# A change to a kernel

A Trainium2 kernel in raw Bass. Each change is traced through the code before it is run; then its result is given, and at the end why.

## The inputs

From the reference program:

~~~python
kernel_name = 'mk_flamingo_gated_d1_seqx_r4_b667d5'
~~~

The reference program's inputs, by name, type and shape:

~~~text
x: float32 [4, 512, 256]
ctx_1024: float32 [4, 1601, 256]
itok_BxS_0_511: int32 [4, 512]
g_xattn: float32 [1]
g_ffn: float32 [1]
L0_xattn_Wq: float32 [256, 256]
L0_xattn_Wkv: float32 [512, 256]
L0_xattn_Wo: float32 [256, 256]
L0_ffn_gate_w: float32 [8, 256]
L0_ffn_w1: float32 [8, 256, 1024]
L0_ffn_b1: float32 [8, 1024]
L0_ffn_w2: float32 [8, 1024, 256]
L0_ffn_b2: float32 [8, 256]
~~~

## The kernel

This version passes the check below. Parts that the changes do not touch are left out, as marked.

~~~python
from contextlib import ExitStack, nullcontext
import concourse.bass as bass
from concourse import mybir
P = 128
F32 = mybir.dt.float32
F16 = mybir.dt.float16
BF16 = mybir.dt.bfloat16
I32 = mybir.dt.int32
U8 = mybir.dt.uint8
U32 = mybir.dt.uint32
ALU = mybir.AluOpType
ACT = mybir.ActivationFunctionType
AX_X = mybir.AxisListType.X
HEADS, WIN, TOP_K = 16, 4, 2
EPS = 1e-5
MASKED = -3.0e38
X_SCALE, W_SCALE, H_SCALE = 64.0, 64.0, 4.0
W_UNSCALE = 1.0 / (H_SCALE * W_SCALE) / W_SCALE
def flamingo_layer(nc, x, ctx_in, seg, g_xattn, g_ffn, Wq, Wkv, Wo, gate_w, w1, b1, w2, b2, out):
    B, S, D = x.shape
    CTX = ctx_in.shape[1]
    E, _, F = w1.shape
    T = B * S // P
    TPB = S // P
    HD = D // HEADS
    KC = D // P
    FC = F // P
    NT = T * TOP_K + E - 1
    FULL = T * TOP_K
    LAST_LOOPED = (FULL - 3) // 4 * 4
    N_TOK = B * S
    CHUNKS = CTX // P
    UNITS = 4 * E
    UC = KC * F // 2
    assert TPB == 4 and KC == 2 and FC == 8 and T == 16 and UNITS == 2 * T and D == 256
    xd = nc.dram_tensor("tokens_split", (N_TOK + P, 2 * D), F16).ap()
    acc = nc.dram_tensor("rows_sum", (N_TOK + P, D), F32).ap()
    kvd = nc.dram_tensor("keys_values", (B * CTX, 2 * D), F32).ap()
# ... lines 39 to 48 left out
    with ExitStack() as ctx:
        def sb(name, shape, dt):
            return ctx.enter_context(nc.sbuf_tensor(name, shape, dt))
        def sem(name):
            return ctx.enter_context(nc.semaphore(name))
# ... lines 54 to 59 left out
        WqT = sb("WqT", [P, KC, D], F32)
# ... lines 61 to 66 left out
        gates = sb("gates", [P, 2], F32)
        tanh_g = sb("tanh_g", [P, 2], F32)
# ... lines 69 to 76 left out
        before = sb("before", [P, P], F16)
# ... lines 78 to 125 left out
        col_val = kv3[:, :, :, :].rearrange("p a b c -> p (a b c)").bitcast(F16)[:, 0:2 * T * 3 * NT]\
            .rearrange("p (n i q) -> p n i q", i=3, q=NT)
        b2_rows = [w[:, i, :] for w in (WqT, WoT) for i in range(2)]
        flat_x2T = x2T[:, :, :].rearrange("p k c -> p (k c)")
        flat_aT = aT[:, :, :].rearrange("p k c -> p (k c)")
        spare = seg16[:, :].bitcast(F32)
        def over(i, *dims, spare=spare):
            names = " ".join("abc"[:len(dims)])
            n = 1
            for d in dims:
                n *= d
            return spare[:, i:i + n].rearrange(f"p ({names}) -> p {names}", **dict(zip("abc", dims)))
# ... lines 138 to 147 left out
        r_tot = over(512, E, T)
        r_go = sb("r_go", [P, E, T], F32)
        r_inc = over(640, E, T)
        r_exc = over(768, E, T)
        r_ni = sb("r_ni", [P, E], I32)
        r_ti = sb("r_ti", [P, E], I32)
        r_tf = sb("r_tf", [P, E], F32)
        r_one = sb("r_one", [P, E], F32)
        r_end = sb("r_end", [P, E], F32)
        r_start = sb("r_start", [P, E], F32)
        r_base = over(896, T, E)
        r_tmp = over(0, T, E, spare=xn[:, :])
        r_slot = over(0, 2, T, spare=flat_aT)
        r_si = over(32, 2, T, spare=flat_aT).bitcast(I32)
        r_qi = over(64, 2, T, spare=flat_aT).bitcast(I32)
        r_ri = over(96, 2, T, spare=flat_aT).bitcast(I32)
        r_pair = flat_aT[:, 128:192].bitcast(F16).rearrange("p (v n) -> p v n", v=4)
        r_w = sb("r_w", [P, 2, T], F32)
        r_comb = over(128, T, E, spare=xn[:, :])
        r_combT = last_places[0:E, :].bitcast(F32).rearrange("e (t p) -> e t p", p=P)
        pad_row = sb("pad_row", [P, 1], F32)
        l_w = flat_x2T[:, 3 * NT:4 * NT]
        l_empty = flat_x2T[:, 0 * NT:1 * NT]
        l_idx = flat_x2T[:, 1 * NT:2 * NT]
        slot_row = sb("slot_row", [P, NT], I32)
        slot_w = sb("slot_w", [P, NT], F32)
        l_cmp = over(0, NT, E, spare=kv_rest[0])
        l_e = flat_x2T[:, 2 * NT:3 * NT]
        tile_e = sb("tile_e", [P, NT], I32)
        tiles_i = sb("tiles_i", [P, 1], I32)
        gcol = sb("gcol", [P, 2, 1], I32)
        scol = sb("scol", [P, 2, 1], I32)
        sel0_16 = sel0.bitcast(F16)
        xg = [sel0_16[:, 512 * i:512 * i + 512] for i in range(2)]
        xT = [sel0_16[:, 1024 + 512 * i:1536 + 512 * i].rearrange("p (a c) -> p a c", a=4) for i in range(2)]
        y_sb = [sel0[:, 1024 + 256 * i:1280 + 256 * i] for i in range(2)]
        h32 = [sel1[:, 1024 * i:1024 * i + 1024] for i in range(2)]
        kv16 = kv_words.bitcast(F16)
        h_hi = [kv16[:, 1024 * i:1024 * i + 1024] for i in range(2)]
        h_lo = [kv16[:, 2048 + 1024 * i:3072 + 1024 * i] for i in range(2)]
        ps = ctx.enter_context(nc.psum_tensor("ps", [P, 8, 512], F32))
        ps_t = ps[:, 0, :]
        ps_q = ps[:, 1, :]
        ps_sel = ps[:, 2:6, :]
        ps_a = ps[:, 6, :]
        ps_o = ps[:, 7, :]
        ps_ctxT = [ps_t, ps_q, ps_o, ps_a]
        b2_bank = [ps_a, ps_t, ps_sel[:, 0, :], ps_sel[:, 1, :]]
        ps_x16 = ps[:, 0, :].bitcast(F16)
        ps_h = [ps[:, 1:3, :].rearrange("p a c -> p (a c)"), ps[:, 3:5, :].rearrange("p a c -> p (a c)")]
        ps_y = [ps[:, 5, :], ps[:, 6, :]]
        names = """unused x_in0 x_in1 x_in2 x_in3 seg_in wraw_in small_in ctx_in w_in0 w_in1 w_in2 w_in3 consts cast_consts
            seg_cast seg_f segt_ps seg_ps seg_all setup seg_flag gates_t ps_wT ps_small wT small_T ctxT_ps ctxT_sb
            kv_ps kv_hi kv_r kv_mid kv_done
            g_ctx g_ctxT_ps g_ctxT g_kv_ps g_kv g_stored g_col g_rows
            stats1 aggr1 var1 rstd1_ok xn_ok xnT_ps xnT_ok q_ps hot_ok sel_ps sel_ok
            kprod scored masked topped shifted exped summed inverted prob_ok v_ok aT_ps aT_ok o_ps
            x1_ok stats2 aggr2 var2_ok rstd2_ok x2_ok x2hi_ok xsplit_ok xd_out0 xd_out1 x2T_ps x2T_ok logit_ps logit_ok
            w_scaled w_hi_ok0 w_hi_ok1 w_lo_ok0 w_lo_ok1 zero_out
            rt rt_exp rt_ps list_ps combT_ps combT_ok b2_ps b2_rows_ok acc_ok acc_out
            gcol_ok scol_ok gathered0 gathered1 xT_ps xT_ok h_ps silu_ok hhi_ok hlo_ok y_ps y_ok scattered out_done""".split()
        s = {n: sem(n) for n in names}
        block = ctx.enter_context(nc.Block())
        def wait(eng, name, value):
            if not isinstance(value, int) or value > 0:
                eng.wait_ge(s[name], value)
        def wait_apart(eng, name, value):
            wait(eng, name, value)
            if not isinstance(value, int):
                eng.sem_inc(s["unused"], 1)
        def half_count(t, parity):
            return 8 * (t - parity) + 16
        def attention_steps(eng, step, lead, lag):
            def fixed(t):
                step(t, t % 4, lambda d: 0 <= t + d < T)
            for t in range(-lead, 4):
                fixed(t)
            with eng.Fori(1, 3) as b:
                for k in range(4):
                    step(b * 4 + k, k, lambda d: True)
            for t in range(12, T + lag):
                fixed(t)
        def expert_steps(eng, step, lead, lag):
            def fixed(q):
                step(q, q % 4, lambda d: 0 <= q + d < NT)
            for q in range(-lead, 4):
                fixed(q)
            with eng.Fori(1, LAST_LOOPED // 4) as i:
                for k in range(4):
                    step(i * 4 + k, k, lambda d: True)
            for q in range(LAST_LOOPED, NT + lag):
                fixed(q)
        def tile_count(eng):
            return eng.value_load(tiles_i[0:1, 0:1], min_val=FULL, max_val=NT)
        def filled(eng, tiles, q):
            return eng.If(tiles > q) if isinstance(q, int) and q >= FULL else nullcontext()
        def at(v):
            return slice(v, v + 1) if isinstance(v, int) else bass.ds(v, 1)
        def tile_of(ap, v):
            return ap[:, at(v), :].rearrange("p o c -> p (o c)")
        def spread_mid(ap, n):
            return ap.rearrange("p (o c) -> p o c", o=1).to_broadcast([P, n, ap.shape[1]])
        def raw(u):
            return w_parts[:, at(u + 2), :, :].rearrange("p o a c -> p (o a c)").bitcast(F32)
        def part_of(u, a):
            return w_parts[:, at(u), a, :].rearrange("p o c -> p (o c)")
        def flag(eng):
            eng.wait_ge(s["seg_flag"], 1)
            return eng.value_load(general_i[0:1, 0:1], min_val=0, max_val=1)
        @block.sync
        def _(sp):
# ... lines 259 to 267 left out
            def chunk(n, row):
                sp.dma_start(ctx_g, ctx_rows[bass.ds(row, P), :]).then_inc(s["g_ctx"], 16)
                sp.wait_ge(s["g_kv"], n + 1)
                sp.dma_start(kvd[bass.ds(row, P), :], kv_g).then_inc(s["g_stored"], 16)
                wait_apart(sp, "g_stored", n * 16 + 16)
            def weights_in(t, k):
                e = t // 2 if isinstance(t, int) else (t - k) // 2 + k // 2
                if k % 2 == 0:
                    src = w1_v[at(e), :, :, :].rearrange("o p k f -> p (o k) f")
                    shape = dict(k=KC)
                else:
                    src = w2_v[at(e), :, :, :].rearrange("o p c n -> p (o c) n")
                    shape = dict(k=FC)
                places = slice(2 * t + 2, 2 * t + 4) if isinstance(t, int) else bass.ds(t * 2 + 2, 2)
                dst = w_parts[:, places, :, :].rearrange("p u a c -> p (u a c)").bitcast(F32)\
                    .rearrange("p (k n) -> p k n", **shape)
                sp.dma_start(dst, src).then_inc(s[f"w_in{k}"], 16)
# ... lines 285 to 296 left out
            def step(t, k, live):
                if live(4):
                    wait_apart(sp, f"w_in{k}", (t - k) * 4 + 16)
                    weights_in(t + 4, k)
                if live(-2):
                    wait_apart(sp, "xsplit_ok", t - 1)
                    sp.dma_start(xd_v[at(t - 2), :, :].rearrange("o p d -> p (o d)"),
                                 xsplit[:, k % 2, :]).then_inc(s[f"xd_out{k % 2}"], 16)
            attention_steps(sp, step, 0, 2)
# ... lines 306 to 310 left out
            tiles = tile_count(sp)
            wait_apart(sp, "scattered", tiles * 16)
            sp.dma_start(out_rows, acc[0:N_TOK, :]).then_inc(s["out_done"], 16)
            sp.wait_ge(s["out_done"], 16)
            for n in range(2):
                sp.wait_ge(s[f"xd_out{n}"], 16 * T // 2)
            sp.wait_ge(s["zero_out"], 32)
        @block.gpsimd
        def _(pool):
# ... lines 320 to 338 left out
            pool.wait_ge(s["aggr1"], T)
            pool.tensor_scalar(rstd1[:, :], mv1[:, :, 1], EPS, None, ALU.add).then_inc(s["var1"], 1)
            pool.wait_ge(s["var1"], 1)
            pool.tensor_tensor(rstd1[:, :], rstd1[:, :], half[:, :], ALU.pow).then_inc(s["rstd1_ok"], 1)
            general = flag(pool)
            def step(t, k, live):
                if live(1):
                    with pool.If(general > 0):
# ... lines 347 to 349 left out
                        for j in range(WIN):
                            pool.tensor_copy(win_col[:, j, :], win_i[:, at(t + 1), j]).then_inc(s["g_col"], 1)
                        wait_apart(pool, "g_col", t * WIN + 2 * WIN)
                        for j in range(WIN):
                            pool.indirect_dma_start(sel[:, (k + 1) % 2, j, :], None, kvd,
                                                    bass.IndirectOffsetOnAxis(win_col[:, j, :], 0))\
                                .then_inc(s["g_rows"], 16)
# ... lines 357 to 364 left out
                if live(0):
                    pool.wait_ge(s["prob_ok"], t + 1)
                    v = sel[:, k % 2, :, D:2 * D].rearrange("p j (h d) -> p j h d", d=HD)
                    pr = prob[:, k % 2, :, :].rearrange("p j (h o) -> p j h o", o=1).to_broadcast([P, WIN, HEADS, HD])
                    pool.tensor_tensor(v, v, pr, ALU.mult).then_inc(s["v_ok"], 1)
                if live(-1):
                    n = (k + 1) % 2
                    wait_apart(pool, "aggr2", t)
                    pool.tensor_scalar(var2[:, :], mv2[:, n, 1:2], EPS, X_SCALE ** -2, ALU.add, ALU.mult).then_inc(s["var2_ok"], 1)
                    pool.wait_ge(s["var2_ok"], t)
                    pool.tensor_tensor(rstd2[:, n, :], var2[:, :], half[:, 0:1], ALU.pow)\
# ... lines 376 to 381 left out
            def add_b2(t):
                pool.wait_ge(s["b2_rows_ok"], t + 1)
                pool.tensor_tensor(xs[:, t, :], b2_rows[t % 4], xs[:, t, :], ALU.add).then_inc(s["acc_ok"], 1)
            for t in range(T):
                add_b2(t)
            for n in range(2):
                pool.wait_ge(s[f"xd_out{n}"], 16 * T // 2)
            pool.wait_ge(s["zero_out"], 32)
            pool.wait_ge(s["rt"], RT_LIST)
            tiles = tile_count(pool)
            def moe(q, k, live):
                if live(3):
                    n = (k + 1) % 2
                    with filled(pool, tiles, q + 3):
                        wait(pool, f"gathered{n}", half_count(q + 1, n))
                        pool.tensor_copy(gcol[:, n, :], slot_row[:, at(q + 3)]).then_inc(s["gcol_ok"], 1)
                        wait(pool, "gcol_ok", q + 4)
                        wait_apart(pool, "xT_ps", q + 2)
                        pool.indirect_dma_start(xg[n], None, xd, bass.IndirectOffsetOnAxis(gcol[:, n, :], 0))\
                            .then_inc(s[f"gathered{n}"], 16)
                if live(-1):
                    n = (k + 1) % 2
                    if isinstance(q, int) and q == 1:
                        pool.wait_ge(s["acc_out"], 16 * B)
                    with filled(pool, tiles, q - 1):
                        wait(pool, "scattered", q * 16 - 16)
                        pool.tensor_copy(scol[:, n, :], slot_row[:, at(q - 1)]).then_inc(s["scol_ok"], 1)
                        wait(pool, "scol_ok", q)
                        wait_apart(pool, "y_ok", q)
                        pool.indirect_dma_start(acc, bass.IndirectOffsetOnAxis(scol[:, n, :], 0), y_sb[n], None,
                                                compute_op=ALU.add).then_inc(s["scattered"], 16)
            expert_steps(pool, moe, 3, 1)
            wait_apart(pool, "scattered", tiles * 16)
        @block.scalar
        def _(act):
            act.dma_start(gates[:, 0:1], g_xattn.rearrange("(o n) -> o n", o=1).to_broadcast([P, 1]))\
                .then_inc(s["small_in"], 16)
            act.dma_start(gates[:, 1:2], g_ffn.rearrange("(o n) -> o n", o=1).to_broadcast([P, 1]))\
                .then_inc(s["small_in"], 16)
            act.dma_start(b1_raw[:, :], b1.rearrange("e (c p) -> (e c) p", p=P)).then_inc(s["small_in"], 16)
            act.dma_start(gate_raw[:, :], gate_w).then_inc(s["small_in"], 16)
            act.dma_start(b2_sb[:, :], b2).then_inc(s["small_in"], 16)
            act.wait_ge(s["small_in"], 80)
            act.activation(tanh_g[:, :], gates[:, :], ACT.Tanh).then_inc(s["gates_t"], 1)
            act.wait_ge(s["seg_ps"], 1)
            act.wait_ge(s["seg_flag"], 1)
            for g in range(4):
                act.activation(seg16[:, 512 * g:512 * g + 512], ps_ctxT[g], ACT.Copy).then_inc(s["seg_all"], 1)
            act.wait_ge(s["ps_wT"], 1)
            act.activation(WqT[:, :, :].rearrange("p k c -> p (k c)"), ps_sel[:, 0, :], ACT.Copy).then_inc(s["wT"], 1)
            act.activation(WkvT[:, 0, :], ps_sel[:, 1, :], ACT.Copy).then_inc(s["wT"], 1)
            act.activation(WkvT[:, 1, :], ps_sel[:, 2, :], ACT.Copy).then_inc(s["wT"], 1)
            act.activation(WoT[:, :, :].rearrange("p k c -> p (k c)"), ps_sel[:, 3, :], ACT.Copy).then_inc(s["wT"], 1)
            act.wait_ge(s["ps_small"], 1)
            act.activation(gateT[:, :, :].rearrange("p k c -> p (k c)"), ps_a[:, 0:KC * E], ACT.Copy)\
                .then_inc(s["small_T"], 1)
            act.activation(b1T[:, :], ps_a[:, 64:64 + E * FC], ACT.Copy).then_inc(s["small_T"], 1)
            for b in range(B):
                act.wait_ge(s["ctxT_ps"], b + 1)
                act.activation(ctxT[b][:, :, :].rearrange("p k c -> p (k c)"), ps_ctxT[b][:, 0:256], ACT.Copy)\
                    .then_inc(s["ctxT_sb"], 1)
            for b in range(B + 1):
                if b < B:
                    act.wait_ge(s["kv_ps"], b + 1)
                    act.activation(kv3[:, 0, b, :], ps_sel[:, b, :], ACT.Copy).then_inc(s["kv_hi"], 1)
                if b > 0:
                    act.wait_ge(s["kv_r"], b)
                    act.activation(kv3[:, 1, b - 1, :], kv_rest[(b - 1) % 2], ACT.Copy).then_inc(s["kv_mid"], 1)
            general = flag(act)
            def chunk(n):
                act.wait_ge(s["g_ctxT_ps"], n + 1)
                act.activation(ctxT_g.rearrange("p k c -> p (k c)"), ps_t[:, 0:256], ACT.Copy).then_inc(s["g_ctxT"], 1)
                act.wait_ge(s["g_kv_ps"], n + 1)
                act.activation(kv_g, ps_sel[:, 0, :], ACT.Copy).then_inc(s["g_kv"], 1)
            with act.If(general > 0):
                with act.Fori(0, B * (CHUNKS + 1)) as n:
                    chunk(n)
            def step(t, k, live):
                if live(1):
                    act.wait_ge(s["xnT_ps"], t + 2)
                    wait(act, "q_ps", t + 1)
                    act.activation(xnT[:, :, :].rearrange("p k c -> p (k c)"), ps_t[:, 0:256], ACT.Copy)\
                        .then_inc(s["xnT_ok"], 1)
                if live(-1):
                    act.wait_ge(s["aT_ps"], t)
                    wait(act, "o_ps", t - 1)
                    act.activation(aT[:, :, :].rearrange("p k c -> p (k c)"), ps_a[:, 0:256], ACT.Copy)\
                        .then_inc(s["aT_ok"], 1)
                if live(0):
                    act.wait_ge(s[f"w_in{k}"], (t - k) * 4 + 16)
                    wait_apart(act, "w_lo_ok0", t)
                    act.activation(part_of(t * 2, 0), raw(t * 2), ACT.Copy, scale=W_SCALE).then_inc(s["w_hi_ok0"], 1)
                if live(-2):
                    act.wait_ge(s["x2T_ps"], t - 1)
# ... lines 476 to 514 left out
            def moe(q, k, live):
                if live(0):
                    n = k % 2
                    with filled(act, tiles, q):
                        e = act.value_load(tile_e[0:1, at(q)], min_val=0, max_val=E - 1)
                        biases = b1T[:, bass.ds(e * FC, FC)]
                        wait(act, "hlo_ok", q * 2 - 2)
                        for c in range(FC):
                            if c % 4 == 0:
                                act.wait_ge(s["h_ps"], q * 2 + (c // 4 + 1))
                            act.activation(h32[n][:, c * P:c * P + P], ps_h[n][:, c * P:c * P + P], ACT.Silu,
                                           bias=biases[:, c:c + 1], scale=1.0 / (X_SCALE * W_SCALE))\
                                .then_inc(s["silu_ok"], 1)
            act.wait_ge(s["rt"], RT_LIST)
            tiles = tile_count(act)
            expert_steps(act, moe, 0, 0)
        @block.tensor
        def _(pe):
            pe.wait_ge(s["consts"], 8)
            pe.wait_ge(s["seg_cast"], 1)
            for g in range(4):
                mm = pe.matmul(ps_ctxT[g], ones16[0:1, :], seg16[0:1, 512 * g:512 * g + 512], start=True, stop=True)
            mm.then_inc(s["seg_ps"], 1)
            pe.wait_ge(s["wraw_in"], 48)
# ... lines 539 to 545 left out
            mm.then_inc(s["ps_wT"], 1)
            pe.wait_ge(s["small_in"], 80)
            pe.wait_ge(s["seg_all"], 4)
            for c in range(KC):
                pe.transpose(ps_a[:, c * E:c * E + E], gate_raw[:, c * P:c * P + P], ident[0:E, 0:E])
            pe.transpose(ps_a[:, 64:64 + E * FC], b1_raw[:, :], ident[0:E * FC, 0:E * FC]).then_inc(s["ps_small"], 1)
            pe.wait_ge(s["seg_f"], 1)
            pe.wait_ge(s["wT"], 4)
# ... lines 554 to 568 left out
            def chunk(n):
                pe.wait_ge(s["g_ctx"], n * 16 + 16)
                for c in range(KC):
                    mm = pe.transpose(ps_t[:, P * c:P * c + P], ctx_g[:, c * P:c * P + P], ident[:, :])
                mm.then_inc(s["g_ctxT_ps"], 1)
                pe.wait_ge(s["g_ctxT"], n + 1)
                for c in range(KC):
                    mm = pe.matmul(ps_sel[:, 0, :], ctxT_g[:, c, :], WkvT[:, c, :], start=(c == 0), stop=(c == KC - 1))
                mm.then_inc(s["g_kv_ps"], 1)
# ... lines 578 to 581 left out
            def step(t, k, live):
# ... lines 583 to 610 left out
                if live(1):
                    with pe.If(general < 1):
                        pe.wait_ge(s["hot_ok"], t + 2)
                        for j in range(WIN):
                            wait(pe, "sel_ok", t * WIN + (j + 1))
                            for m in range(3):
                                if isinstance(t, int):
                                    rows = kv3[:, m, (t + 1) // TPB, :]
                                else:
                                    rows = kv3[:, m, bass.ds(pe_batch[0] + (1 if k == 3 else 0), 1), :]\
                                        .rearrange("p o c -> p (o c)")
                                mm = pe.matmul(ps_sel[:, j, :], onehot[:, (k + 1) % 2, j, :], rows,
# ... lines 623 to 632 left out
                if live(1):
                    pe.wait_ge(s["xnT_ok"], t + 2)
                    wait(pe, "kprod", t + 1)
                    for c in range(KC):
                        mm = pe.matmul(ps_q[:, 0:D], xnT[:, c, :], WqT[:, c, :], start=(c == 0), stop=(c == KC - 1))
                    mm.then_inc(s["q_ps"], 1)
            pe_batch = [None]
            def attention_pe():
                def fixed(t):
                    step(t, t % 4, lambda d: 0 <= t + d < T)
                for t in range(-1, 4):
                    fixed(t)
                with pe.Fori(1, 3) as b:
                    pe_batch[0] = b
                    for k in range(4):
                        step(b * 4 + k, k, lambda d: True)
                for t in range(12, T + 2):
                    fixed(t)
            attention_pe()
            pe.wait_ge(s["rt"], RT_PAIRS)
            m16 = r_m16[:, :, :].rearrange("p t e -> p (t e)")
            pe.matmul(ps_q[:, 0:P], before[:, :], m16, start=True, stop=True)
            pe.matmul(ps_q[:, P:2 * P], ones16[:, :], m16, start=True, stop=True).then_inc(s["rt_ps"], 1)
            pe.wait_ge(s["rt"], RT_COMB)
            for t in range(T):
# ... lines 658 to 660 left out
            def b2_part(t):
                if t < 4:
                    pe.wait_ge(s["combT_ok"], 4)
                wait(pe, "b2_rows_ok", t - 3)
                pe.matmul(b2_bank[t % 4][:, 0:D], r_combT[:, t, :], b2_sb[:, :], start=True, stop=True)\
                    .then_inc(s["b2_ps"], 1)
            for t in range(T):
                b2_part(t)
            for n in range(2 * T):
                if n % T == 0:
                    pe.wait_ge(s["rt"], RT_HOT + n // T)
                mm = pe.matmul(ps_o[:, 0:3 * NT], row_hot[:, n, :],
                               col_val[:, n, :, :].rearrange("p i q -> p (i q)"),
                               start=(n == 0), stop=(n == 2 * T - 1))
            mm.then_inc(s["list_ps"], 1)
            pe.wait_ge(s["w_lo_ok0"], T)
            pe.wait_ge(s["w_lo_ok1"], T)
            pe.wait_ge(s["b2_rows_ok"], T)
            pe.wait_ge(s["rt"], RT_LIST)
            tiles = tile_count(pe)
            expert_of = [pe.alloc_register(f"expert_{n}") for n in range(4)]
            expert_before = {n: pe.alloc_register(f"expert_before_{n}") for n in (3, 0)}
            w_bytes = w_parts[:, :, :, :].rearrange("p u a c -> p (u a c)").bitcast(U8)
            def expert_byte(register):
                return pe.snap(pe.snap(register, min_val=0, max_val=E - 1) * (4 * 2 * UC * 2))
            def weights_at(first, unit, part, column, n):
                return w_bytes[:, bass.ds(first + (((unit * 2 + part) * UC + column) * 2), n * 2)].bitcast(F16)
            def up_chunk(q, n, c, first):
                products = []
                for kc in range(KC):
                    hi = weights_at(first, kc, 0, c * P, P)
                    lo = weights_at(first, kc, 1, c * P, P)
                    products += [(hi, xT[n][:, kc, :]), (hi, xT[n][:, KC + kc, :]), (lo, xT[n][:, kc, :])]
                for i, (w, xx) in enumerate(products):
                    mm = pe.matmul(ps_h[n][:, c * P:c * P + P], w, xx, start=(i == 0), stop=(i == len(products) - 1))
                if c % 4 == 3:
                    mm.then_inc(s["h_ps"], 1)
            def inputs_ready(q):
                wait_apart(pe, "xT_ok", q + 2)
            def down_chunk(q, n, c, first):
                rhi = weights_at(first, KC + c // 4, 0, c % 4 * D, D)
                rlo = weights_at(first, KC + c // 4, 1, c % 4 * D, D)
                hi, lo = h_hi[n][:, c * P:c * P + P], h_lo[n][:, c * P:c * P + P]
                pe.matmul(ps_y[n][:, 0:D], hi, rhi, start=(c == 0), stop=False)
                pe.matmul(ps_y[n][:, 0:D], hi, rlo, start=False, stop=False)
                mm = pe.matmul(ps_y[n][:, 0:D], lo, rhi, start=False, stop=(c == FC - 1))
                if c == FC - 1:
                    mm.then_inc(s["y_ps"], 1)
            def turn(q, n):
                wait(pe, f"gathered{n}", half_count(q, n))
                for h in range(4):
                    mm = pe.transpose(ps_x16[:, h * P:h * P + P], xg[n][:, h * P:h * P + P], ident16[:, :])
                mm.then_inc(s["xT_ps"], 1)
            def moe(q, k, live):
                n = (k + 1) % 2
                up, down = expert_of[(k + 1) % 4], expert_before.get((k - 1) % 4, expert_of[(k - 1) % 4])
                if isinstance(q, int) and q == -1:
                    pe.reg_load(up, tile_e[0:1, 0:1])
                if isinstance(q, int) and q + 1 >= FULL:
                    if live(1):
                        with filled(pe, tiles, q + 1):
                            first = expert_byte(up)
                            inputs_ready(q)
                            for c in range(FC):
                                up_chunk(q + 1, n, c, first)
                    if live(2):
                        with filled(pe, tiles, q + 2):
                            turn(q + 2, n ^ 1)
                    with filled(pe, tiles, q - 1):
                        first = expert_byte(down)
                        pe.wait_ge(s["hlo_ok"], q * 2)
                        for c in range(FC):
                            down_chunk(q - 1, n, c, first)
                else:
                    if live(1):
                        up_first = expert_byte(up)
                        inputs_ready(q)
                    if live(-1):
                        down_first = expert_byte(down)
                    for c in range(FC):
                        if live(1):
                            up_chunk(q + 1, n, c, up_first)
                        if live(-1):
                            down_chunk(q - 1, n, c, down_first)
                        if live(2) and c == FC // 2:
                            with filled(pe, tiles, q + 2):
                                turn(q + 2, n ^ 1)
                if k == 3:
# ... lines 749 to 751 left out
                    if live(2):
                        count = min(4, NT - 2 - q) if isinstance(q, int) else 4
                        some = slice(q + 2, q + 2 + count) if isinstance(q, int) else bass.ds(q + 2, count)
                        pe.reg_load([expert_of[(1 + m) % 4] for m in range(count)], tile_e[0:1, some])
            expert_steps(pe, moe, 2, 1)
        @block.vector
        def _(dve):
# ... lines 759 to 765 left out
            dve.wait_ge(s["cast_consts"], 5)
            v.tensor_scalar(pad_row[:, :], part[:, 0:1], float(N_TOK + 1), None, ALU.add).then_inc(s["cast_consts"], 1)
            dve.wait_ge(s["seg_in"], 32)
            v.tensor_copy(segr[:, :], segr_i[:, :]).then_inc(s["seg_f"], 1)
# ... lines 770 to 772 left out
            dve.wait_ge(s["seg_cast"], 2)
            v.tensor_scalar(general_i[:, :], seg_max[:, :], float(P), None, ALU.is_ge).then_inc(s["seg_flag"], 1)
            for b in range(B):
                dve.wait_ge(s[f"x_in{b}"], 16)
# ... lines 777 to 784 left out
            for j in range(WIN):
                v.tensor_scalar(mask[:, :, j], segt[:, :], float(j), MASKED, ALU.is_lt, ALU.mult)
                v.tensor_scalar(win_f[:, :, j], segt[:, :], float(-j), 0.0, ALU.add, ALU.max).then_inc(s["seg_cast"], 1)
            dve.wait_ge(s["seg_cast"], 3 + WIN)
            for b in range(B):
                last = v.tensor_scalar(win_i[:, TPB * b:TPB * b + TPB, :], win_f[:, TPB * b:TPB * b + TPB, :],
                                       float(CTX - 1), float(b * CTX), ALU.min, ALU.add)
            last.then_inc(s["setup"], 1)
            for b in range(B + 1):
# ... lines 794 to 802 left out
            dve.wait_ge(s["rstd1_ok"], 1)
            dve.wait_ge(s["gates_t"], 1)
            dve.wait_ge(s["seg_all"], 4)
            dve.wait_ge(s["zero_out"], 32)
            general = flag(dve)
            def step(t, k, live):
                c, n = k % 2, (k + 1) % 2
                if live(0):
                    keys = sel[:, c, :, 0:D]
                    dve.wait_ge(s["q_ps"], t + 1)
                    dve.wait_ge(s["sel_ok"], t * WIN + WIN)
                    v.tensor_tensor(keys, keys, spread_mid(ps_q[:, 0:D], WIN), ALU.mult).then_inc(s["kprod"], 1)
                if live(-2):
                    dve.wait_ge(s["rstd2_ok"], t - 1)
                    wait(dve, "x2T_ps", t - 2)
                    wait(dve, "xsplit_ok", t - 2)
                    row = tile_of(xs, t - 2)
                    v.tensor_scalar(x2[:, :], row, mv2[:, c, 0:1], rstd2[:, c, :], ALU.subtract, ALU.mult)\
                        .then_inc(s["x2_ok"], 1)
                if live(0):
# ... lines 823 to 829 left out
                if live(0):
                    dve.wait_ge(s["scored"], t + 1)
                    m = tile_of(mask, t).rearrange("p (j o) -> p j o", o=1).to_broadcast([P, WIN, HEADS])
                    v.tensor_tensor(score[:, c, :, :], score[:, c, :, :], m, ALU.add).then_inc(s["masked"], 1)
                if live(2):
                    wait(dve, "xnT_ps", t + 2)
                    v.tensor_scalar(xn[:, :], tile_of(xs, t + 2), mv1[:, at(t + 2), 0], rstd1[:, at(t + 2)],
                                    ALU.subtract, ALU.mult).then_inc(s["xn_ok"], 1)
                if live(0):
                    dve.wait_ge(s["masked"], t + 1)
# ... lines 840 to 866 left out
                if live(-1):
                    dve.wait_ge(s["o_ps"], t)
                    row = tile_of(xs, t - 1)
                    v.scalar_tensor_tensor(out=row, in0=ps_o[:, 0:D], scalar=tanh_g[:, 0:1], in1=row,
                                           op0=ALU.mult, op1=ALU.add).then_inc(s["x1_ok"], 1)
                if live(0):
                    dve.wait_ge(s["w_hi_ok0"], t + 1)
# ... lines 874 to 884 left out
            def link(ins):
                done[0] += 1
                ins.then_inc(s["rt"], 1)
                dve.wait_ge(s["rt"], done[0])
            def by_expert(ap):
                return ap.rearrange("p (t o) -> p t o", o=1).to_broadcast([P, T, E])
# ... lines 891 to 895 left out
            dve.wait_ge(s["rt_exp"], 1)
            link(v.tensor_reduce(r_sum[:, :], r_ex[:, :, :], AX_X, ALU.add))
            link(v.reciprocal(r_rs[:, :], r_sum[:, :]))
            link(v.tensor_tensor(r_p[:, :, :], r_ex[:, :, :], by_expert(r_rs[:, :]), ALU.mult))
            for t in range(T):
                ins = v.max(r_m8[:, t, :], r_p[:, t, :])
# ... lines 902 to 910 left out
            link(ins)
            link(v.tensor_tensor(r_m16[:, :, :], r_oh[:, 0, :, :], r_oh[:, 1, :, :], ALU.add))
            assert done[0] == RT_PAIRS
            for a in range(2):
                ins = v.tensor_scalar(r_w[:, a, :], r_m8[:, :, a], tanh_g[:, 1:2], None, ALU.mult)
            link(ins)
            for a in range(2):
                ins = v.tensor_tensor((r_ex, r_tmp)[a][:, :, :], r_oh[:, a, :, :], by_expert(r_w[:, a, :]), ALU.mult)
            link(ins)
            link(v.tensor_tensor(r_comb[:, :, :], r_ex[:, :, :], r_tmp[:, :, :], ALU.add))
            assert done[0] == RT_COMB
            w_all = r_w[:, :, :].rearrange("p a t -> p (a t)")
            link(v.tensor_scalar(w_all, w_all, W_SCALE, None, ALU.mult))
            link(v.tensor_copy(r_pair[:, 2, :], w_all))
            link(v.tensor_tensor(r_pair[:, 3, :], w_all, r_pair[:, 2, :], ALU.subtract))
# ... lines 926 to 928 left out
            link(v.tensor_tensor_scan(r_inc[:, :, :].rearrange("p e t -> p (e t)"),
                                      r_go[:, :, :].rearrange("p e t -> p (e t)"),
                                      r_tot[:, :, :].rearrange("p e t -> p (e t)"), 0.0, ALU.mult, ALU.add))
            link(v.tensor_tensor(r_exc[:, :, :], r_inc[:, :, :], r_tot[:, :, :], ALU.subtract))
            link(v.tensor_scalar(r_ni[:, :], r_inc[:, :, T - 1], float(P - 1), None, ALU.add))
            link(v.tensor_scalar(r_ti[:, :], r_ni[:, :], 7, None, ALU.logical_shift_right))
            link(v.tensor_copy(r_tf[:, :], r_ti[:, :]))
            link(v.tensor_tensor_scan(r_end[:, :], r_one[:, :], r_tf[:, :], 0.0, ALU.mult, ALU.add))
            link(v.tensor_tensor(r_start[:, :], r_end[:, :], r_tf[:, :], ALU.subtract))
            link(v.tensor_scalar(r_start[:, :], r_start[:, :], float(P), None, ALU.mult))
            link(v.tensor_tensor(r_base[:, :, :], ps_q[:, 0:P].rearrange("p (t e) -> p t e", e=E),
                                 r_exc[:, :, :].rearrange("p e t -> p t e"), ALU.add))
            link(v.tensor_tensor(r_base[:, :, :], r_base[:, :, :], spread_mid(r_start[:, :], T), ALU.add))
            for a in range(2):
                link(v.tensor_tensor(r_tmp[:, :, :], r_oh[:, a, :, :], r_base[:, :, :], ALU.mult))
                link(v.tensor_reduce(r_slot[:, a, :], r_tmp[:, :, :], AX_X, ALU.add))
            link(v.tensor_copy(r_si[:, :, :], r_slot[:, :, :]))
            v.tensor_scalar(r_qi[:, :, :], r_si[:, :, :], 7, None, ALU.logical_shift_right)
            link(v.tensor_scalar(r_ri[:, :, :], r_si[:, :, :], P - 1, None, ALU.bitwise_and))
            v.tensor_copy(r_pair[:, 0, :], r_qi[:, :, :].rearrange("p a t -> p (a t)"))
            link(v.tensor_copy(r_pair[:, 1, :], r_ri[:, :, :].rearrange("p a t -> p (a t)")))
            dve.wait_ge(s["aT_ps"], T)
            def over_tiles(value, n):
                return value.rearrange("p (n o) -> p n o", o=1).to_broadcast([P, value.shape[1], n])
            link(v.tensor_tensor(col_val[:, :, 0, :], spread_mid(iota16[:, 0:NT], 2 * T),
                                 over_tiles(r_pair[:, 0, :], NT), ALU.is_equal))
            v.tensor_tensor(col_val[:, :, 1, :], col_val[:, :, 0, :], over_tiles(r_pair[:, 2, :], NT), ALU.mult)
            link(v.tensor_tensor(col_val[:, :, 2, :], col_val[:, :, 0, :], over_tiles(r_pair[:, 3, :], NT), ALU.mult))
            for a in range(2):
                half_val = col_val[:, T * a:T * a + T, 0, :]
                v.tensor_tensor(half_val, half_val, over_tiles(tok16[:, :], NT), ALU.mult)
            for a in range(2):
                link(v.tensor_tensor(row_hot[:, T * a:T * a + T, :], spread_mid(iota16[:, :], T),
# ... lines 962 to 966 left out
            link(v.tensor_tensor(l_cmp[:, :, :], spread_mid(r_end[:, :], NT), tiles, ALU.is_le))
            link(v.tensor_reduce(l_e[:, :], l_cmp[:, :, :], AX_X, ALU.add))
            v.tensor_copy(tiles_i[:, :], r_end[:, E - 1:E])
            link(v.tensor_scalar(tile_e[:, :], l_e[:, :], float(E - 1), None, ALU.min))
            dve.wait_ge(s["list_ps"], 1)
            link(v.tensor_scalar(l_empty[:, :], ps_o[:, 0:NT], 0.5, pad_row[:, 0:1], ALU.is_lt, ALU.mult))
            link(v.tensor_scalar(l_idx[:, :], ps_o[:, 0:NT], -1.0, None, ALU.add))
            v.tensor_scalar(l_w[:, :], ps_o[:, 2 * NT:3 * NT], W_UNSCALE, None, ALU.mult)
            link(v.tensor_tensor(slot_row[:, :], l_idx[:, :], l_empty[:, :], ALU.add))
            link(v.scalar_tensor_tensor(out=slot_w[:, :], in0=ps_o[:, NT:2 * NT], scalar=W_UNSCALE,
                                        in1=l_w[:, :], op0=ALU.mult, op1=ALU.add))
            assert done[0] == RT_LIST
            tiles = tile_count(dve)
            def moe(q, k, live):
                n, m = k % 2, (k + 1) % 2
                if live(0):
                    with filled(dve, tiles, q):
                        for h in range(2):
                            cols = slice(512 * h, 512 * h + 512)
                            dve.wait_ge(s["silu_ok"], q * FC + 4 * (h + 1))
                            wait(dve, "y_ps", q - 1)
                            v.tensor_scalar(h_hi[n][:, cols], h32[n][:, cols], H_SCALE, None, ALU.mult)\
                                .then_inc(s["hhi_ok"], 1)
                            dve.wait_ge(s["hhi_ok"], q * 2 + (h + 1))
                            v.scalar_tensor_tensor(out=h_lo[n][:, cols], in0=h32[n][:, cols], scalar=H_SCALE,
                                                   in1=h_hi[n][:, cols], op0=ALU.mult, op1=ALU.subtract)\
                                .then_inc(s["hlo_ok"], 1)
                if live(2):
                    with filled(dve, tiles, q + 2):
                        dve.wait_ge(s["xT_ps"], q + 3)
                        wait(dve, "h_ps", q * 2 + 2)
                        v.tensor_copy(xT[n].rearrange("p a c -> p (a c)"), ps_x16[:, 0:512]).then_inc(s["xT_ok"], 1)
                if live(-1):
                    with filled(dve, tiles, q - 1):
                        dve.wait_ge(s["y_ps"], q)
                        wait(dve, "scattered", q * 16 - 32)
                        v.tensor_scalar(y_sb[m], ps_y[m][:, 0:D], slot_w[:, at(q - 1)], None, ALU.mult)\
                            .then_inc(s["y_ok"], 1)
            expert_steps(dve, moe, 2, 1)
RT_SHIFT, RT_PAIRS, RT_COMB, RT_HOT, RT_LIST = 2, 10, 13, 37, 45
_INS = ["x", "ctx_1024", "itok_BxS_0_511", "g_xattn", "g_ffn", "L0_xattn_Wq", "L0_xattn_Wkv", "L0_xattn_Wo",
        "L0_ffn_gate_w", "L0_ffn_w1", "L0_ffn_b1", "L0_ffn_w2", "L0_ffn_b2"]
def kernel(**inputs):
    import numpy as _np
    import concourse.bacc as _bacc
    from concourse import mybir as _mybir
    from concourse.bass_utils import run_bass_kernel_spmd as _run
    nc = _bacc.Bacc("TRN2", target_bir_lowering=False, num_devices=1)
    arrays, args = {}, []
    for name in _INS:
        a = _np.ascontiguousarray(inputs[name])
        arrays[f"in_{name}"] = a
        args.append(nc.dram_tensor(f"in_{name}", a.shape, _mybir.dt.from_np(a.dtype), kind="ExternalInput").ap())
    shape = inputs["x"].shape
    args.append(nc.dram_tensor("out_0", shape, _mybir.dt.float32, kind="ExternalOutput").ap())
    flamingo_layer(nc, *args)
    r = _run(nc, [arrays], core_ids=[0])
    return r.results[0]["out_0"]
~~~

## The check

Each version is built for the chip and then run in the instruction-level simulator with its race detector on. The run must end, and the outputs must be finite and agree with the reference within bounds. A version can fail by a data race, a semaphore race, a deadlock, NaN or inf, wrong values, a read of memory that it has not written, or a refusal by the build. The simulator fills memory that was never written with NaN and refuses most reads of bytes that still belong to an earlier tile.

## Change 1, to the kernel above

~~~diff
--- before.py
+++ after.py
@@ -181,6 +181,7 @@
         xg = [sel0_16[:, 512 * i:512 * i + 512] for i in range(2)]
         xT = [sel0_16[:, 1024 + 512 * i:1536 + 512 * i].rearrange("p (a c) -> p a c", a=4) for i in range(2)]
         y_sb = [sel0[:, 1024 + 256 * i:1280 + 256 * i] for i in range(2)]
+        y_low = [WqT[:, i, :] for i in range(2)]
         h32 = [sel1[:, 1024 * i:1024 * i + 1024] for i in range(2)]
         kv16 = kv_words.bitcast(F16)
         h_hi = [kv16[:, 1024 * i:1024 * i + 1024] for i in range(2)]
@@ -205,7 +206,7 @@
             x1_ok stats2 aggr2 var2_ok rstd2_ok x2_ok x2hi_ok xsplit_ok xd_out0 xd_out1 x2T_ps x2T_ok logit_ps logit_ok
             w_scaled w_hi_ok0 w_hi_ok1 w_lo_ok0 w_lo_ok1 zero_out
             rt rt_exp rt_ps list_ps combT_ps combT_ok b2_ps b2_rows_ok acc_ok acc_out
-            gcol_ok scol_ok gathered0 gathered1 xT_ps xT_ok h_ps silu_ok hhi_ok hlo_ok y_ps y_ok scattered out_done""".split()
+            gcol_ok scol_ok gathered0 gathered1 xT_ps xT_ok h_ps silu_ok hhi_ok hlo_ok y_ps y_low_ok y_ok scattered out_done""".split()
         s = {n: sem(n) for n in names}
         block = ctx.enter_context(nc.Block())
         def wait(eng, name, value):
@@ -421,8 +422,6 @@
             act.dma_start(b1_raw[:, :], b1.rearrange("e (c p) -> (e c) p", p=P)).then_inc(s["small_in"], 16)
             act.dma_start(gate_raw[:, :], gate_w).then_inc(s["small_in"], 16)
             act.dma_start(b2_sb[:, :], b2).then_inc(s["small_in"], 16)
-            act.wait_ge(s["small_in"], 80)
-            act.activation(tanh_g[:, :], gates[:, :], ACT.Tanh).then_inc(s["gates_t"], 1)
             act.wait_ge(s["seg_ps"], 1)
             act.wait_ge(s["seg_flag"], 1)
             for g in range(4):
@@ -436,6 +435,8 @@
             act.activation(gateT[:, :, :].rearrange("p k c -> p (k c)"), ps_a[:, 0:KC * E], ACT.Copy)\
                 .then_inc(s["small_T"], 1)
             act.activation(b1T[:, :], ps_a[:, 64:64 + E * FC], ACT.Copy).then_inc(s["small_T"], 1)
+            act.wait_ge(s["small_in"], 80)
+            act.activation(tanh_g[:, :], gates[:, :], ACT.Tanh).then_inc(s["gates_t"], 1)
             for b in range(B):
                 act.wait_ge(s["ctxT_ps"], b + 1)
                 act.activation(ctxT[b][:, :, :].rearrange("p k c -> p (k c)"), ps_ctxT[b][:, 0:256], ACT.Copy)\
@@ -698,14 +699,16 @@
             def inputs_ready(q):
                 wait_apart(pe, "xT_ok", q + 2)
             def down_chunk(q, n, c, first):
+                both = weights_at(first, KC + c // 4, 0, c % 4 * D, 2 * UC).rearrange("p (a c) -> p a c", a=2)[:, :, 0:D]
                 rhi = weights_at(first, KC + c // 4, 0, c % 4 * D, D)
-                rlo = weights_at(first, KC + c // 4, 1, c % 4 * D, D)
                 hi, lo = h_hi[n][:, c * P:c * P + P], h_lo[n][:, c * P:c * P + P]
-                pe.matmul(ps_y[n][:, 0:D], hi, rhi, start=(c == 0), stop=False)
-                pe.matmul(ps_y[n][:, 0:D], hi, rlo, start=False, stop=False)
-                mm = pe.matmul(ps_y[n][:, 0:D], lo, rhi, start=False, stop=(c == FC - 1))
-                if c == FC - 1:
-                    mm.then_inc(s["y_ps"], 1)
+                sides = ps_y[n].rearrange("p (a c) -> p a c", a=2)
+                if c < FC - 1:
+                    pe.matmul(sides, hi, both, start=(c == 0), stop=False)
+                    pe.matmul(ps_y[n][:, 0:D], lo, rhi, start=False, stop=False)
+                else:
+                    pe.matmul(ps_y[n][:, 0:D], lo, rhi, start=False, stop=False)
+                    pe.matmul(sides, hi, both, start=False, stop=True).then_inc(s["y_ps"], 1)
             def turn(q, n):
                 wait(pe, f"gathered{n}", half_count(q, n))
                 for h in range(4):
@@ -1000,8 +1003,11 @@
                     with filled(dve, tiles, q - 1):
                         dve.wait_ge(s["y_ps"], q)
                         wait(dve, "scattered", q * 16 - 32)
-                        v.tensor_scalar(y_sb[m], ps_y[m][:, 0:D], slot_w[:, at(q - 1)], None, ALU.mult)\
-                            .then_inc(s["y_ok"], 1)
+                        v.tensor_scalar(y_low[m], ps_y[m][:, D:2 * D], slot_w[:, at(q - 1)], None, ALU.mult)\
+                            .then_inc(s["y_low_ok"], 1)
+                        wait_apart(dve, "y_low_ok", q)
+                        v.scalar_tensor_tensor(out=y_sb[m], in0=ps_y[m][:, 0:D], scalar=slot_w[:, at(q - 1)],
+                                               in1=y_low[m], op0=ALU.mult, op1=ALU.add).then_inc(s["y_ok"], 1)
             expert_steps(dve, moe, 2, 1)
 RT_SHIFT, RT_PAIRS, RT_COMB, RT_HOT, RT_LIST = 2, 10, 13, 37, 45
 _INS = ["x", "ctx_1024", "itok_BxS_0_511", "g_xattn", "g_ffn", "L0_xattn_Wq", "L0_xattn_Wkv", "L0_xattn_Wo",
~~~

### Trace

1. The hunks in order:
   - `y_low` names the two [P, 256] F32 halves of `WqT`.
   - Semaphore `y_low_ok` is added.
   - On ScalarE, the `small_in` wait and the Tanh into `tanh_g` move below the `b1T` copy.
   - `down_chunk` replaces two hi-products with one 512-column matmul into `sides`, the whole of bank 5 or 6. For c = 7 the order is reversed.
   - The VectorE evacuation becomes a scaled read of columns 256:512 into `y_low[m]`, a wait, and a `scalar_tensor_tensor` into `y_sb[m]`.

2. Names and shapes. `WqT` is `[P, KC, D]` F32 with KC = 2 and D = 256, so each `y_low[i]` is [128, 256], which matches `ps_y[m][:, D:2 * D]`. No memory is added. The names list grows by one and holds about 130 entries, under the 256 on the core, of which some are reserved.

3. Tanh move. Does anything wait on `gates_t` before ScalarE can reach its new place?
   - The printed wait is VectorE's `dve.wait_ge(s["gates_t"], 1)`, after its `for b in range(B + 1)` setup loop.
   - ScalarE must first pass `seg_ps`, `seg_flag`, `ps_wT` and `ps_small`. The first, third and fourth come from TensorE, and `seg_flag` from VectorE before that loop.
   - TensorE's printed route to `ps_small` needs `small_in` 80, `seg_all` 4 and the raw weights, none of them from Tanh.
   - VectorE's setup loop may need `kv_hi`, which ScalarE produces after Tanh and without needing VectorE's later wait.

   There is no cycle. The wait for 80 travels with Tanh, so `gates` has landed before it is read. The ScalarE copies left above read PSUM behind their own waits, not the small DMA destinations.

4. The widened weight view. `UC = KC * F // 2` = 1024, and a unit is two parts of 1024 F16, or 4096 bytes.
   - For c = 5, the unit is 2 + 1 = 3 and the column 256. The slice starts at element 3·2048 + 256 and runs 2048 elements. Split as a = 2, c = 1024 and cut to 0:256, it gives part 0 columns 256:512 and part 1 columns 256:512. Those are exactly the old `rhi` and `rlo`.
   - For c = 7, the column is 768, so the uncut slice extends 768 elements into the next unit. Is that out of bounds for the last expert? E = 8, so `first` reaches unit 28 and the unit used is 31. The start byte is 31·4096 + 1536 = 128512 and the end 132608. `raw(u)` uses `u + 2` up to 33, so the tensor has at least 34 units, or 139264 bytes.

   The uncut slice stays inside. After the cut only the two 256-column runs are read, and `w_lo_ok0` and `w_lo_ok1` at T cover all of these before the expert phase.

5. Matmul legality. The moving operand is F16 with 2·256 = 512 columns, the limit. The output is 512 fp32 = 2 KiB, one bank. The stationary operand is unchanged.

6. Accumulation bits. At c = 0, `start=True` over `sides` clears the bank and writes all 512 columns, setting their bits. The Trainium skill's PSUM page says a matmul without that flag adds where the bit is set.
   - c = 0..6: `lo`·`rhi` adds to columns 0:256, and later `sides` matmuls add to both halves.
   - c = 7: the `lo` product adds first, then `sides` adds with `stop=True` and increments `y_ps` once.

   Left half: Σ hi·rhi + lo·rhi. Right half: Σ hi·rlo. Their sum is the old set of three products. TensorE matmuls complete in program order, so `y_ps` on the last one covers the earlier ones.

7. Are columns 256:512 of banks 5 and 6 owned by anyone else in this phase? `ps_h` holds banks 1–4, `ps_x16` bank 0, and the list product bank 7. `b2_bank` uses banks 6, 0, 2 and 3, all drained before TensorE passes `b2_rows_ok` at T. The old `ps_sel` uses of bank 5, those in setup and the attention loop among them, are left behind before `rt` reaches RT_LIST.

8. Can TensorE overwrite a right half not yet read? At a middle trip q = 6, TensorE forms tile 5 in the bank tile 3 used.
   - `inputs_ready(6)` waits `xT_ok` ≥ 8, the copy for tile 7 made in VectorE's step 5.
   - Tile 3 is evacuated in VectorE's step 4, before that. VectorE is strict FIFO, so both new reads are finished.
   - In the tail branch `hlo_ok` ≥ 2q comes from VectorE's step q − 1, still after step q − 2.
   - At q = 1 and 2 the banks are fresh.

   The bank is safe.

9. Who last touched `WqT`? It is also `b2_rows[0]` and `b2_rows[1]`. Pool reads those in `add_b2(t)`. Could VectorE's first `y_low[0]` write (q = 1) meet such a read?
   - It follows `y_ps` ≥ 1, hence `h_ps`, `xT_ok`, `xT_ps` and `gathered0`.
   - The gather is issued after `wait(pool, "gcol_ok", ...)`, on a Pool copy behind all sixteen adds.
   - The Trainium skill's GPSIMD page warns that cores are not mutually ordered. Each core does its shares in order and an instruction completes when all eight have signalled, so `gcol_ok` implies every core finished its adds.

   TensorE's query reads of `WqT` end in attention, before `rt`. The writers of `b2_rows` are in omitted lines, but Pool waits `b2_rows_ok` ahead of each add, so they precede too.

10. Evacuation pair. Is `y_low` read before it lands? `y_low_ok` after tile q − 1 totals q: 1 at q = 1, 6 at q = 6. `wait_apart(dve, "y_low_ok", q)` asks for exactly that. Tiles skipped by `filled` form a suffix, so counts stay contiguous. Only VectorE increments it, and the added bump goes to `unused`, which the printed code never waits on.
   - `y_low[m]` is rewritten two tiles later behind the other tile's `y_low_ok` wait, after its earlier reader in the same FIFO.
   - The `scattered` wait for `q * 16 - 32` stands before both instructions and still protects `y_sb[m]`.
   - The second instruction has one PSUM tensor input and one SBUF input, legal for VectorE. Both operands start at partition 0.

   `y_ok` increments once per tile, so Pool's scatter count is unchanged.

11. Weighing. Omitted parts of `step` and `moe` do not bear on these operands as far as printed lines show; an unseen alias of `WqT` remains a small risk. No fault was found. The riskiest access is the first VectorE write to `y_low[0]` over `b2_rows[0]`, closed by `wait(pool, "gcol_ok", q + 4)` behind the adds. The forecast is a pass.

Verdict before the run: it passes the check (chance of passing: 85 in 100).

### Result

The version passed the check.

## Why change 1 passed

A near version failed with a data race:

~~~text
RaceCondition: Single-core race (core 0)
WRITE(WqT) without proper synchronization with prior op READ(WqT) which is DVE instruction #709, but this WRITE is only synchronized with DVE instructions through #708.
Prior Instruction I-9330 : DVE TensorScalarPtr wait:S[y_low_ok]>=36 out=[dt.float32@sel_set+1280:[[4096, 128], [1, 256]]] in=[dt.float32@ps_set+3072:[[4096, 128], [1, 256]], dt.float32@slot_w_set+35:[[39, 128], [1, 1]], dt.float32@WqT_set:[[512, 128], [1, 256]]] op0=AluOpType.mult reverse0=False op1=AluOpType.add reverse1=False apply_transpose=False is_tensor_scalar_addr=False is_scalar_tensor_tensor=True is_tensor_tensor_scan=False negate_second_output=False  update:S[y_ok]++1
[cut]
~~~

From that version to this one:

~~~diff
--- before.py
+++ after.py
@@ -182,5 +182,5 @@
         xT = [sel0_16[:, 1024 + 512 * i:1536 + 512 * i].rearrange("p (a c) -> p a c", a=4) for i in range(2)]
         y_sb = [sel0[:, 1024 + 256 * i:1280 + 256 * i] for i in range(2)]
-        y_low = WqT[:, 0, :]
+        y_low = [WqT[:, i, :] for i in range(2)]
         h32 = [sel1[:, 1024 * i:1024 * i + 1024] for i in range(2)]
         kv16 = kv_words.bitcast(F16)
@@ -1004,9 +1004,9 @@
                         dve.wait_ge(s["y_ps"], q)
                         wait(dve, "scattered", q * 16 - 32)
-                        v.tensor_scalar(y_low[:, :], ps_y[m][:, D:2 * D], slot_w[:, at(q - 1)], None, ALU.mult)\
+                        v.tensor_scalar(y_low[m], ps_y[m][:, D:2 * D], slot_w[:, at(q - 1)], None, ALU.mult)\
                             .then_inc(s["y_low_ok"], 1)
                         wait_apart(dve, "y_low_ok", q)
                         v.scalar_tensor_tensor(out=y_sb[m], in0=ps_y[m][:, 0:D], scalar=slot_w[:, at(q - 1)],
-                                               in1=y_low[:, :], op0=ALU.mult, op1=ALU.add).then_inc(s["y_ok"], 1)
+                                               in1=y_low[m], op0=ALU.mult, op1=ALU.add).then_inc(s["y_ok"], 1)
             expert_steps(dve, moe, 2, 1)
 RT_SHIFT, RT_PAIRS, RT_COMB, RT_HOT, RT_LIST = 2, 10, 13, 37, 45
~~~

The easiest place to break was reuse of the `y_low` scratch. The checker wants VectorE's overwrite of a buffer ordered after its last reader, VectorE itself included, by a semaphore chain or an explicit drain. That VectorE's own read is included comes from the message.

With two halves, tile 36 writes `y_low[0]`, last read for tile 34. At q = 37, `wait(dve, "scattered", q * 16 - 32)` asks for 560 = 35·16. Tile 34's scatter waited for `y_ok` ≥ 35, that reader's own increment. The earlier `y_low_ok` ≥ 36 also covers it, through a later instruction of the in-order queue.

The near version had one `y_low`. The message's reader waited for `y_low_ok` ≥ 36 and used `slot_w` column 35, so it is tile 35. The unnamed writer is likely tile 36's `tensor_scalar`. `scattered` ≥ 560 does not reach tile 35's reader, and `y_low_ok` ≥ 36 reaches only the `tensor_scalar` before it, likely #708. While tile q exists, its `hhi_ok` wait, on an increment issued after that reader, hides the gap; the race likely appears because tile 37 is empty and `filled` skips it.

The Trainium skill calls VectorE strict FIFO and measures stale reads only for read-after-write, so harm on a chip from this write-after-read is not run.

The trace in hindsight. The forecast was right. Step 10 decided it: "rewritten two tiles later behind the other tile's `y_low_ok` wait" names one of the chains that clears the checker. It credits the `scattered` wait only with `y_sb[m]`, though the same wait also covers `y_low[m]`.

Step 2 is false in "about 130 entries": the printed list holds 111 names after the change. The conclusion, under the 256 on the core, stands.

Steps 3, 4, 7 and 9 lean partly on left-out lines: VectorE's setup loop, the weight-part writers, the attention PSUM use and the writers of `b2_rows`. The pass settles these for the checker, along with the widened weight view and the Pool-to-VectorE reuse of `WqT`.

To carry over. When a change adds a scratch buffer rewritten every tile by the engine that reads it, find the semaphore wait that reaches the last reader before each overwrite, and recheck it in the tail where skipped tiles remove other waits.
